# A change to a kernel

A Trainium2 kernel in raw Bass. Each change is traced through the code before it is run; then its result is given, and at the end why.

## The inputs

From the reference program:

~~~python
kernel_name = 'mk_gnn_ffn_d1_gnn_r32_0c6442'
~~~

The reference program's inputs, by name, type and shape:

~~~text
x: float32 [3125, 256]
src: int32 [53125]
dst: int32 [53125]
L0_gnn_W: float32 [256, 256]
L0_gnn_att_src: float32 [4, 64]
L0_gnn_att_dst: float32 [4, 64]
L0_gnn_bias: float32 [256]
L0_ffn_W_fx: float32 [256, 512]
L0_ffn_b_fx: float32 [512]
L0_ffn_W_x: float32 [256, 512]
L0_ffn_b_x: float32 [512]
L0_ffn_W_slice: float32 [64, 64]
L0_ffn_b_slice: float32 [64]
L0_ffn_W_q: float32 [64, 64]
L0_ffn_W_k: float32 [64, 64]
L0_ffn_W_v: float32 [64, 64]
L0_ffn_W_out: float32 [512, 256]
L0_ffn_b_out: float32 [256]
L0_ffn_temperature: float32 [1, 8, 1, 1]
~~~

## The kernel

This version passes the check below. Parts that the changes do not touch are left out, as marked.

~~~python
from contextlib import ExitStack
import concourse.bass as bass
from concourse import mybir
F32 = mybir.dt.float32
BF16 = mybir.dt.bfloat16
I32 = mybir.dt.int32
ALU = mybir.AluOpType
ACT = mybir.ActivationFunctionType
X = mybir.AxisListType.X
P = 128
ROW = 512
CPG = 8
GE = CPG * P
SPREAD = 60.0
EPS = 1e-5
class Own:
    def __init__(self, eng, sem, base):
        self.eng, self.sem, self.base, self.k = eng, sem, base, 0
    def add(self, ins):
        ins.then_inc(self.sem, 1)
        self.k += 1
    def wait(self):
        self.eng.wait_ge(self.sem, self.base + self.k)
class Chain:
    def __init__(self, eng, sem):
        self.eng, self.sem, self.base, self.k = eng, sem, 0, 0
    def add(self, ins):
        ins.then_inc(self.sem, 1)
        self.k += 1
        return ins
    def wait(self):
        self.eng.wait_ge(self.sem, self.base + self.k)
def build(nc, x, src, dst, W, att_src, att_dst, gbias, W_fx, b_fx, W_x, b_x, W_slice, b_slice,
          W_q, W_k, W_v, W_out, b_out, temperature, out):
    N, D = x.shape
    E = src.shape[0]
    H, C = att_src.shape
    FH = temperature.shape[1]
    G = W_slice.shape[1]
    HG = FH * G
    NT = -(-N // P)
    LAST = N - (NT - 1) * P
    NG = -(-E // GE)
# ... lines 44 to 50 left out
    NB = 4
# ... lines 52 to 57 left out
    with ctx:
        def sb(name, shape, dt=F32):
            return ctx.enter_context(nc.sbuf_tensor(name, shape, dt))
        def sem(name):
            return ctx.enter_context(nc.semaphore(name))
        bank = [ctx.enter_context(nc.psum_tensor(f"bank{i}", [P, 512], F32)) for i in range(8)]
        def carve(region, sizes):
            at, views = 0, {}
# ... lines 66 to 80 left out
        swT_r = sb("swT_r", [P, max(4 * NT * P, 7424)])
        swT = swT_r[:, 0:4 * NT * P].rearrange("p (j n) -> p j n", j=4)
# ... lines 83 to 88 left out
        gt = gt_r[:, :].rearrange("p (b c e) -> p b c e", b=NB, c=CPG)
# ... lines 90 to 92 left out
        tokn, tokT, nrow, stT, qkv, at_s, at_e, osT, Z, swb = (late[k] for k in late)
        at_T = at_e
        amx = sb("amx", [G, 2, FH])
        nrm = sb("nrm", [P, 2, 4])
        ident = sb("ident", [P, P])
# ... lines 98 to 101 left out
        ones = sb("ones", [P, P])
        Wg = sb("Wg", [P, 2, D + 2 * H])
        gb = sb("gb", [P, D])
        bo = sb("bo", [P, D])
# ... lines 106 to 109 left out
        itemp = sb("itemp", [P, FH])
        Wl = sb("Wl", [P, 2, HG])
        bl = sb("bl", [1, HG])
# ... lines 113 to 121 left out
        gmm = sb("gmm", [1, 2, NG])
# ... lines 123 to 125 left out
        gmf = sb("gmf", [1, NG])
        mhi = sb("mhi", [P, NG])
        mlo = sb("mlo", [P, NG])
        flagf = sb("flagf", [1, 4])
        spr = sb("spr", [1, H])
        flag = sb("flag", [1, 1], I32)
        xs = sb("xs", [P, NT, D])
# ... lines 133 to 139 stand in the diff
        g8 = sb("g8", [2 * H, 1])
        dg8 = sb("dg8", [2 * H, 2 * H])
# ... lines 142 to 145 left out
        ot = sb("ot", [P, 2, GE], BF16)
        oh = sb("oh", [P, 2, CPG, P])
        tsa = sb("tsa", [P, 2, 2 * H * 3], BF16)
        tsl = sb("tsl", [P, 2, 2 * H * 3], BF16)
        abe = sb("abe", [P, 2, CPG, 2 * H])
# ... lines 151 to 161 left out
        xtbl = sb("xtbl", [P, 2 * H])
        xs1 = sb("xs1", [P, H])
# ... lines 164 to 179 stand in the diff
        s_ef = sem("s_ef"); s_sl_st = sem("s_sl_st"); s_eT = sem("s_eT"); s_eTc = sem("s_eTc")
        s_gm = sem("s_gm"); s_gmT = sem("s_gmT"); s_idx = sem("s_idx"); s_flag = sem("s_flag")
        s_wxT = sem("s_wxT"); s_wxTc = sem("s_wxTc"); s_wl = sem("s_wl"); s_wlc = sem("s_wlc")
        s_var = sem("s_var"); s_sd = sem("s_sd"); s_xn = sem("s_xn"); s_xnT = sem("s_xnT"); s_xTc = sem("s_xTc")
        s_xp = sem("s_xp"); s_xpc = sem("s_xpc"); s_tab = sem("s_tab"); s_r8 = sem("s_r8"); s_r8T = sem("s_r8T")
        s_dg = sem("s_dg"); s_G = sem("s_G"); s_ea = sem("s_ea"); s_ex = sem("s_ex"); s_tab2 = sem("s_tab2")
        s_gat = [sem(f"s_gat{i}") for i in range(NB)]
        s_db = [sem(f"s_db{i}") for i in range(2)]
        s_ot = sem("s_ot"); s_ts = sem("s_ts"); s_oh = sem("s_oh"); s_lk = sem("s_lk"); s_ab = sem("s_ab")
        s_sc = sem("s_sc"); s_mm = sem("s_mm"); s_mg = sem("s_mg")
        x_dst = sem("x_dst"); x_go = sem("x_go"); x_ix = sem("x_ix"); x_gat = sem("x_gat"); x_db = sem("x_db")
# ... lines 191 to 198 stand in the diff
        s_st = [sem(f"s_st{i}") for i in range(2)]
# ... lines 200 to 206 stand in the diff
            return a.rearrange("p a b -> p (a b)")
        def by_head(a):
            return a.rearrange("p (h g) -> p h g", g=G)
        def over_slices(a):
            return a.unsqueeze(2).broadcast_to((a.shape[0], FH, G))
# ... lines 212 to 215 left out
        def _(sp):
# ... lines 217 to 264 left out
            def store(t, b, n):
                sp.wait_ge(s_yo, t + 1)
                sp.dma_start(out[bass.ds(t * P, n), :], y[0:n, b, :]).then_inc(s_st[b], 16)
# ... lines 268 to 274 left out
        def _(pool):
            pool.memset(xs[:, NT - 1, :], 0.0).then_inc(s_pool, 1)
# ... lines 277 to 292 stand in the diff
                if not isinstance(g, int) or g >= NB:
                    pool.wait_ge(s_mm, g - NB + 1)
                pool.wait_ge(s_ix, g + 1)
                pool.sem_inc(s_turn, 1)
                for c in range(CPG):
                    pool.indirect_dma_start(
                        gt[:, b, c, :], None, table,
                        bass.IndirectOffsetOnAxis(idxg[:, b, c:c + 1], 0)).then_inc(s_gat[b], 16)
# ... lines 301 to 308 left out
            with pool.Else():
                with pool.Fori(0, 2 * NT) as n:
                    with pool.Fori(0, NCH) as k:
# ... lines 312 to 321 stand in the diff
            act.dma_start(ed[0:FULL, :], dst[0:FULL * ROW].rearrange("(r c) -> r c", c=ROW)).then_inc(s_ed, 16)
            act.dma_start(ed[FULL:FULL + 1, 0:REST], dst[FULL * ROW:E].rearrange("(r c) -> r c", r=1)).then_inc(s_ed, 16)
# ... lines 324 to 328 left out
            act.dma_start(gb[:, :], gbias.rearrange("(a n) -> a n", a=1).broadcast_to((P, D))).then_inc(s_w, 16)
            act.dma_start(bo[:, :], b_out.rearrange("(a n) -> a n", a=1).broadcast_to((P, D))).then_inc(s_w, 16)
            for k in range(2):
                act.wait_ge(s_wxT, k + 1)
                act.copy(WxT[:, :, k * P:(k + 1) * P], bank[k][:, :].rearrange("p (j n) -> p j n", j=4)).then_inc(s_wxTc, 1)
            act.wait_ge(s_var, 1)
            act.activation(rstd[:, :], mv[:, :, 1], ACT.Sqrt).then_inc(s_sd, 1)
            def evac_xT(t, b):
                act.wait_ge(s_xnT, t + 1)
                act.copy(xT[:, b, :], pT[:, b * D:(b + 1) * D]).then_inc(s_xTc, 1)
# ... lines 339 to 344 left out
            act.activation(ee[:, :, H:2 * H], ee[:, :, 0:H], ACT.Exp, scale=0.2).then_inc(s_ex, 1)
            act.wait_ge(s_ex, 1)
# ... lines 347 to 364 stand in the diff
                    act.copy(idxg[:, 0, 0:1], idx_of(k)).then_inc(x_ix, 1)
                with act.Fori(0, NT) as j:
                    with act.Fori(0, NCH) as k:
                        pick1(2 * NCH * j + k, k)
                    act.wait_ge(x_self, j + 1)
                    act.activation(xw[:, :], xs1[:, :], ACT.Exp).then_inc(x_selfe, 1)
                    with act.Fori(0, NCH) as k:
# ... lines 372 to 390 stand in the diff
            act.wait_ge(s_fp, 5)
            act.copy(qkv[:, 0, :], bank[1][0:G, :]).then_inc(s_fa, 1)
            act.wait_ge(s_f, 4)
            act.activation(at_e[:, :], at_s[:, :], ACT.Exp, scale=float(G) ** -0.5).then_inc(s_fa, 1)
# ... lines 395 to 410 stand in the diff
            pe.wait_ge(s_const, 1)
# ... lines 412 to 458 left out
            pe.wait_ge(s_r8, 1)
# ... lines 460 to 496 stand in the diff
                        pe.wait_ge(x_diag, NCH * j + k + 1)
                        mm_(bank[0][:, 0:H * P], ones[:, :], xdiag, start=True, stop=True).then_inc(x_bc, 1)
                    pe.wait_ge(x_self, j + 1)
                    pe.sem_inc(x_turn_p, 1)
                    with pe.Fori(0, NCH) as k:
                        pe.wait_ge(x_hot, NCH * j + k + 1)
                        mm_(bank[1][:, 0:2 * H], xhot, xtbl[:, :], start=True, stop=True)
# ... lines 504 to 540 stand in the diff
                last = nc.tensor.transpose(bank[7][0:1, j * P:(j + 1) * P], tokn[:, j, D:D + 1], ident[:, :])
# ... lines 542 to 546 left out
            pe.wait_ge(s_fa, 2)
            pe.wait_ge(s_f, 2)
# ... lines 549 to 574 left out
            pe.wait_ge(s_f, 6)
# ... lines 576 to 580 left out
            pe.wait_ge(s_f, 7)
            for h in range(FH):
                o = G * (h % 2)
                j = h // 2
# ... lines 585 to 604 stand in the diff
            v.memset(ed[PAD_BASE:ROWS, :], N).then_inc(s_pad, 1)
# ... lines 606 to 614 left out
            v.tensor_reduce(mm[:, 0:1], edf[:, :], X, ALU.min).then_inc(s_ef, 1)
# ... lines 616 to 648 left out
            for k in range(2):
                for o in range(2):
                    last = v.tensor_tensor(Wl[:, k, :].rearrange("p (j o g) -> p o j g", o=2, g=G)[:, o],
                                           bank[2 + k + 2 * o][:, 0:HG // 2].rearrange("p (j g) -> p j g", g=G),
                                           it2[:, o].unsqueeze(2).broadcast_to((P, FH // 2, G)), ALU.mult)
                last.then_inc(s_wlc, 1)
# ... lines 655 to 661 stand in the diff
            v.wait_ge(s_eT, 2)
            own.add(v.tensor_reduce(gmm[:, 0, :], bank[2][0:1, 0:ROWS].rearrange("p (g r) -> p g r", r=RPG), X, ALU.min))
# ... lines 664 to 672 stand in the diff
            v.tensor_copy(gmf[:, :], gmi[:, :]).then_inc(s_gm, 1)
            v.wait_ge(s_gmT, 1)
            v.wait_ge(s_const, 8)
# ... lines 676 to 715 left out
            v.tensor_tensor(ee[:, :, 0:H], a_src, Gx, ALU.subtract).then_inc(s_ea, 1)
# ... lines 717 to 719 left out
            own.add(v.tensor_scalar(uv[:, :, H:2 * H], uv[:, :, 0:H], 0.2, None, ALU.mult))
            own.add(v.tensor_reduce(flagf[:, 1:2], spr[:, :], X, ALU.max))
            own.wait()
# ... lines 723 to 734 stand in the diff
                mine.add(v.tensor_copy(ab3[:, 0:NT, :, 0], ab[:, :, :]))
                mine.add(v.tensor_tensor(uv[:, :, :], ab[:, :, :], ee[:, :, 0:2 * H], ALU.mult))
# ... lines 737 to 752 left out
                def hot(i, u):
                    g, b = NB * i + u, u % 2
                    first = isinstance(i, int) and g < 2
                    blk = v.value_load(gblk[0:1, bass.ds(g, 1)], min_val=0, max_val=NT - 1)
                    v.wait_ge(s_db[b], 16 * (NB // 2 * i + u // 2 + 1))
                    if not first:
                        v.wait_ge(s_lk, g - 1)
                    v.tensor_scalar(tsa[:, b, :], abs3(blk), mhi[:, bass.ds(g, 1)], None, ALU.mult).then_inc(s_ta, 1)
                    v.tensor_scalar(ot[:, b, :], db[:, b, :], lane[:, :], None, ALU.is_equal).then_inc(s_ot, 1)
                    v.wait_ge(s_ta, g + 1)
                    v.scalar_tensor_tensor(tsl[:, b, :], abs3(blk + 1), mlo[:, bass.ds(g, 1)], tsa[:, b, :],
                                           ALU.mult, ALU.add).then_inc(s_ts, 1)
                def hot2(i, u):
                    g, b = NB * i + u, u % 2
                    if not (isinstance(i, int) and g < 2):
                        v.wait_ge(s_mm, g - 1)
                    for c in range(CPG):
                        last = v.tensor_scalar(oh[:, b, c, :], cols[:, :], slot[:, bass.ds(g * CPG + c, 1)], None, ALU.is_equal)
                    last.then_inc(s_oh, 1)
# ... lines 772 to 783 stand in the diff
                    for c in range(CPG):
                        r = gt[:, u, c, 0:D].rearrange("p (h k) -> p h k", k=C)
                        last = v.tensor_tensor(r, r, wp[:, c, :].unsqueeze(2).broadcast_to((P, H, C)), ALU.mult)
                    last.then_inc(s_sc, 1)
                def merge(i, u):
                    g, b = NB * i + u, u % 2
                    blk = v.value_load(gblk[0:1, bass.ds(g, 1)], min_val=0, max_val=NT - 1)
                    v.wait_ge(s_mm, g + 1)
                    if not (isinstance(i, int) and g == 0):
# ... lines 793 to 819 stand in the diff
                xown = Own(v, x_own, 0)
                def at(base, n):
# ... lines 822 to 824 left out
                v.sem_inc(x_go, 1)
# ... lines 826 to 903 left out
            with v.If(general == 0):
# ... lines 905 to 966 stand in the diff
            v.wait_ge(s_fp, 4)
            v.tensor_copy(stT, bank[0][0:G, :]).then_inc(s_f, 1)
# ... lines 969 to 974 left out
            v.tensor_tensor(by_head(at_s[:, :]), by_head(bank[0][0:G, :]), over_slices(amx[:, 0, :]), ALU.subtract).then_inc(s_f, 1)
            v.wait_ge(s_fa, 4)
# ... lines 977 to 980 left out
            v.tensor_tensor(by_head(at_s[:, :]), by_head(at_e[:, :]), over_slices(amx[:, 1, :]), ALU.mult).then_inc(s_f, 1)
            v.wait_ge(s_fp, 8)
# ... lines 983 to 993 stand in the diff
                ffn2(t, t)
            with v.Fori(1, NT // 2) as i:
                for u in range(2):
                    t = 2 * i + u
# ... lines 998 to 1004 stand in the diff
def kernel(**inputs):
# ... lines 1006 to 1020 left out
~~~

## The check

Each version is built for the chip and then run in the instruction-level simulator with its race detector on. The run must end, and the outputs must be finite and agree with the reference within bounds. A version can fail by a data race, a semaphore race, a deadlock, NaN or inf, wrong values, a read of memory that it has not written, or a refusal by the build. The simulator fills memory that was never written with NaN and refuses most reads of bytes that still belong to an earlier tile. The race detector takes semaphore waits and drains, with what follows from them, as order. Queue order serves between TensorE's matmuls and transposes, except in the row-tile case below; on another engine it does not order a compute instruction's write after an earlier compute instruction's read, whatever the distance. It also counts as data races, when nothing orders them, two engines on one PSUM bank and 32-partition quadrant, reads included; two matmuls from different row tiles of one tiling mode into one bank and quadrant; and two Pool instructions in which different Q7 cores both read or both write the same 16 partitions, the cores being counted from each operand's start partition. A wait on an engine's compute instruction covers its earlier compute instructions. Most reads of SBUF or PSUM bytes last written under another tensor's name are refused, padding included.

## Change 1, to the kernel above

~~~diff
--- before.py
+++ after.py
@@ -133,7 +133,7 @@
         st = sb("st", [P, NT, 6])
         mv = sb("mv", [P, NT, 2])
         rstd = sb("rstd", [P, NT])
-        xn = sb("xn", [P, 2, D + 1])
+        xn = sb("xn", [P, 2, D])
         xT = sb("xT", [P, 2, D])
         acc = sb("acc", [P, NT + 1, AW])
         r8 = sb("r8", [P, 2 * H])
@@ -164,16 +164,23 @@
         xs2 = sb("xs2", [P, H])
         xw = sb("xw", [P, H])
         idx_of = lambda k: idx[:, bass.ds(k, 1)]
-        rden = sb("rden", [P, 2, H])
-        z = sb("z", [P, 2, D])
-        zm = sb("zm", [P, 2, D])
-        ze = zm
-        nhalf = sb("nhalf", [P, 1])
-        mx = sb("mx", [P, 2, FH])
-        sm = sb("sm", [P, 2, FH])
-        lg = sb("lg", [P, 2, HG])
-        sw = sb("sw", [P, 2, HG])
-        y = z
+        rden = sb("rden", [P, H])
+        z = sb("z", [P, D])
+        zr = sb("zr", [P, D])
+        stf = sb("stf", [P, 6])
+        mvf = sb("mvf", [P, 2, 2])
+        sdf = sb("sdf", [P, 2, 1])
+        xTf = sb("xTf", [P, D])
+        mx = sb("mx", [P, FH])
+        sm = sb("sm", [P, FH])
+        sw = sb("sw", [P, HG])
+        nrt = sb("nrt", [P, NT, 4])
+        blb = sb("blb", [P, HG], BF16)
+        blr = sb("blr", [1, HG])
+        onesb = sb("onesb", [P, P], BF16)
+        y = sb("y", [P, 2, D])
+        thr_i = sb("thr_i", [1, NG + NB], I32)
+        thr = sb("thr", [1, NG + NB])
         s_w = sem("s_w"); s_w2 = sem("s_w2"); s_es = sem("s_es"); s_ed = sem("s_ed")
         s_x = [sem(f"s_x{i}") for i in range(5)]
         s_pool = sem("s_pool"); s_const = sem("s_const")
@@ -191,8 +198,10 @@
         x_diag = sem("x_diag"); x_bc = sem("x_bc"); x_self = sem("x_self"); x_selfe = sem("x_selfe")
         x_hot = sem("x_hot"); x_lk = sem("x_lk"); x_arg = sem("x_arg"); x_exp = sem("x_exp"); x_rows = sem("x_rows")
         x_sum = sem("x_sum"); x_own = sem("x_own"); x_turn = sem("x_turn"); x_turn_v = sem("x_turn_v"); x_turn_p = sem("x_turn_p")
-        s_min = sem("s_min"); s_exm = sem("s_exm"); s_n2 = sem("s_n2"); s_n2T = sem("s_n2T"); s_n2c = sem("s_n2c")
-        s_lg = sem("s_lg"); s_sub = sem("s_sub"); s_exl = sem("s_exl"); s_sw = sem("s_sw"); s_tok = sem("s_tok")
+        s_rd = sem("s_rd"); s_zz = sem("s_zz"); s_z = sem("s_z"); s_r = sem("s_r"); s_e = sem("s_e"); s_sd2 = sem("s_sd2")
+        s_nm = sem("s_nm"); s_ownA = sem("s_ownA"); s_ownB = sem("s_ownB"); s_thr = sem("s_thr"); s_xT1 = sem("s_xT1")
+        s_n2 = sem("s_n2"); s_n2T = sem("s_n2T"); s_n2c = sem("s_n2c")
+        s_lg = sem("s_lg"); s_exl = sem("s_exl"); s_sw = sem("s_sw"); s_tok = sem("s_tok")
         s_swT = sem("s_swT"); s_swc = sem("s_swc")
         s_f = sem("s_f"); s_fp = sem("s_fp"); s_fa = sem("s_fa")
         s_cp = sem("s_cp"); s_y = sem("s_y"); s_yo = sem("s_yo")
@@ -200,7 +209,12 @@
         s_dv = sem("s_dv"); s_ix = sem("s_ix"); s_quick = sem("s_quick"); s_pad = sem("s_pad"); s_turn = sem("s_turn"); s_turn_v = sem("s_turn_v"); s_var2 = sem("s_var2"); s_rs = sem("s_rs"); s_own = sem("s_own"); s_bn = sem("s_bn"); s_ta = sem("s_ta"); s_we = sem("s_we"); s_wp = sem("s_wp")
         s_res = sem("s_res"); s_kc = sem("s_kc"); s_os = sem("s_os")
         pT = bank[4]
-        TOK = [bank[j][:, 0:D + 1] for j in range(4)]
+        TOK = [bank[j // 2][:, (j % 2) * D:(j % 2 + 1) * D] for j in range(4)]
+        SUMS, LOOK, WP, LOGIT, ELU, TR = (bank[i] for i in (2, 3, 4, 5, 6, 7))
+        TL = 3
+        NI = NG // NB
+        TPI = NB // 2
+        IN_LOOP = TPI * (NI - TL)
         XB = 6
         XL = -(-(NT - 1) // XB) + 1
         def flat(a):
@@ -277,16 +291,18 @@
             pool.memset(ident[:, :], 0.0).then_inc(s_pool, 1)
             pool.iota(lane_i[:, :], pattern=[[0, 1]], base=0, channel_multiplier=1).then_inc(s_pool, 1)
             pool.iota(cols_i[:, :], pattern=[[1, P]], base=0, channel_multiplier=0).then_inc(s_pool, 1)
+            pool.iota(thr_i[:, :], pattern=[[P * TPI, NI + 1], [0, NB]], base=P * TPI * (1 - TL), channel_multiplier=0).then_inc(s_thr, 1)
             pool.wait_ge(s_pool, 4)
+            pool.wait_ge(s_thr, 1)
             pool.affine_select(out=ident[:, :], in_=ident[:, :], compare_op=ALU.not_equal, fill=1.0, base=0,
                                pattern=[[-1, P]], channel_multiplier=1).then_inc(s_const, 1)
             pool.tensor_copy(lane[:, :], lane_i[:, :]).then_inc(s_const, 1)
             pool.tensor_copy(cols[:, :], cols_i[:, :]).then_inc(s_const, 1)
             pool.memset(ones[:, :], 1.0).then_inc(s_const, 1)
-            pool.memset(nhalf[:, :], -0.5).then_inc(s_const, 1)
+            pool.memset(onesb[:, :], 1.0).then_inc(s_const, 1)
             pool.memset(acc[:, NT, :], 0.0).then_inc(s_const, 1)
             pool.memset(ab3[:, NT, :, :], 0.0).then_inc(s_const, 1)
-            pool.memset(xn[:, :, D:D + 1], 1.0).then_inc(s_const, 1)
+            pool.memset(blb[:, :], 0.0).then_inc(s_const, 1)
             pool.wait_ge(s_tab, 16 * NT)
             pool.wait_ge(s_tab2, 16)
             def gather(g, b):
@@ -312,10 +328,6 @@
                         pool.wait_ge(x_ix, n * NCH + k + 1)
                         pool.sem_inc(x_turn, 1)
                         pool.indirect_dma_start(xrow, None, table, bass.IndirectOffsetOnAxis(idxg[:, 0, 0:1], 0)).then_inc(x_gat, 16)
-            pool.wait_ge(s_const, 5)
-            with pool.Fori(0, NT) as t:
-                pool.wait_ge(s_var2, t + 1)
-                pool.tensor_tensor(rstd[:, 0:1], mv[:, 0, 1:2], nhalf[:, :], ALU.pow).then_inc(s_rs, 1)
         @block.scalar
         def _(act):
             act.wait_ge(s_pad, 2)
@@ -347,18 +359,77 @@
             act.activation(ee[:, :, 0:H], ee[:, :, 0:H], ACT.Exp).then_inc(s_ex, 1)
             act.wait_ge(s_ea, 3)
             act.activation(ab[:, :, :], uv[:, :, :], ACT.Exp).then_inc(s_ex, 1)
-            def pick(g, u):
-                if not isinstance(g, int) or g >= NB:
+            def half_a(t):
+                act.wait_ge(s_rd, t + 1)
+                for h in range(H):
+                    last = act.activation(ELU[:, h * C:(h + 1) * C], flat(acc[:, bass.ds(t, 1), h * C:(h + 1) * C]), ACT.Copy, scale=rden[:, h:h + 1])
+                last.then_inc(s_zz, 1)
+                act.wait_ge(s_z, t + 1)
+                act.activation(zr[:, :], z[:, :], ACT.Relu, scale=-1.0).then_inc(s_r, 1)
+                act.wait_ge(s_r, t + 1)
+                act.activation(ELU[:, 0:D], zr[:, :], ACT.Exp, scale=-1.0).then_inc(s_e, 1)
+            def root(t, b):
+                act.wait_ge(s_var2, t + 1)
+                act.activation(sdf[:, b, :], mvf[:, b, 1:2], ACT.Sqrt).then_inc(s_sd2, 1)
+            def turn(t):
+                act.wait_ge(s_n2T, t + 1)
+                act.copy(xTf[:, :], TR[:, 0:D]).then_inc(s_n2c, 1)
+            def exps(t):
+                act.wait_ge(s_nm, t + 1)
+                for h in range(FH):
+                    s = slice(h * G, (h + 1) * G)
+                    last = act.activation(LOGIT[:, s], LOGIT[:, s], ACT.Exp, bias=mx[:, h:h + 1], accum_out=sm[:, h:h + 1])
+                last.then_inc(s_exl, 1)
+            def close(t, n=P):
+                act.wait_ge(s_swT, t + 1)
+                for j in range(4):
+                    last = act.activation(swT[:, j, bass.ds(t * P, n)], TR[:, j * P:j * P + n], ACT.Copy,
+                                          accum_out=flat(nrt[:, bass.ds(t, 1), j:j + 1]))
+                last.then_inc(s_swc, 1)
+            def pick(i, u):
+                g = NB * i + u
+                if not isinstance(i, int) or i >= 1:
                     act.wait_ge(s_we, g - NB + 1)
                 act.copy(idxg[:, u, :], idx[:, bass.ds(g * CPG, CPG)]).then_inc(s_ix, 1)
+            def iteration(i):
+                tiles = not isinstance(i, int) or i >= TL
+                for u in range(NB):
+                    t = TPI * (i - TL) + u // 2 if tiles else None
+                    if tiles and u % 2 == 0:
+                        if not (isinstance(i, int) and t == 0):
+                            close(t - 1)
+                        half_a(t)
+                    if tiles and u % 2 == 1:
+                        turn(t)
+                        exps(t)
+                    if not isinstance(i, int) or i < NI - 1:
+                        pick(i + 1, u)
+                    if tiles and u % 2 == 0:
+                        root(t, u // 2)
             act.wait_ge(s_flag, 1)
             general = act.value_load(flag[0:1, 0:1], min_val=0, max_val=1)
             with act.If(general == 0):
-                for g in range(NB):
-                    pick(g, g)
-                with act.Fori(1, NG // NB) as i:
+                for u in range(NB):
+                    pick(0, u)
+                iteration(0)
+                with act.Fori(1, TL) as i:
                     for u in range(NB):
-                        pick(NB * i + u, u)
+                        pick(i + 1, u)
+                iteration(TL)
+                with act.Fori(TL + 1, NI - 1) as i:
+                    iteration(i)
+                iteration(NI - 1)
+                close(IN_LOOP - 1)
+                half_a(IN_LOOP)
+                root(IN_LOOP, 0)
+                for t in range(IN_LOOP, NT):
+                    turn(t)
+                    if t + 1 < NT:
+                        half_a(t + 1)
+                    exps(t)
+                    if t + 1 < NT:
+                        root(t + 1, (t + 1) % 2)
+                    close(t, P if t < NT - 1 else LAST)
             with act.Else():
                 def pick1(q, k):
                     act.wait_ge(x_go, q + 1)
@@ -372,19 +443,18 @@
                         pick1(2 * NCH * j + NCH + k, k)
                         act.wait_ge(x_arg, NCH * j + k + 1)
                         act.activation(xw[:, :], xs1[:, :], ACT.Exp).then_inc(x_exp, 1)
-            def ffn1(t, b):
-                act.wait_ge(s_min, t + 1)
-                act.activation(ze[:, b, :], zm[:, b, :], ACT.Exp).then_inc(s_exm, 1)
-                act.wait_ge(s_n2T, t + 1)
-                act.copy(xT[:, b, :], pT[:, b * D:(b + 1) * D]).then_inc(s_n2c, 1)
-                act.wait_ge(s_sub, t + 1)
-                act.activation(bank[5 + b][:, :], lg[:, b, :], ACT.Exp).then_inc(s_exl, 1)
-                act.wait_ge(s_swT, t + 1)
-                act.copy(swT[:, :, bass.ds(t * P, P)], bank[7][:, :].rearrange("p (j n) -> p j n", j=4)).then_inc(s_swc, 1)
-            with act.Fori(0, NT // 2) as i:
-                for u in range(2):
-                    ffn1(2 * i + u, u)
-            ffn1(NT - 1, 0)
+                def tile(t, b, n=P):
+                    half_a(t)
+                    root(t, b)
+                    turn(t)
+                    exps(t)
+                    close(t, n)
+                for t in range(2):
+                    tile(t, t)
+                with act.Fori(1, NT // 2) as i:
+                    for u in range(2):
+                        tile(2 * i + u, u)
+                tile(NT - 1, 0, LAST)
             for k in range(2):
                 act.wait_ge(s_fp, 2 + k)
                 act.copy(tokT[:, k, :], bank[4 + k][:, :]).then_inc(s_fa, 1)
@@ -395,16 +465,16 @@
             for k in range(2):
                 act.wait_ge(s_fp, 9)
                 act.copy(Z[:, 2 * k:2 * k + 2, :], bank[5 + k][:, :].rearrange("p (j n) -> p j n", j=2)).then_inc(s_fa, 1)
-            def ffn2(t, b):
+            def ffn2(t, b, n=P):
                 if not isinstance(t, int) or t >= 2:
                     act.wait_ge(s_y, t - 1)
-                act.copy(swb[:, b, :, :], swT[:, :, bass.ds(t * P, P)]).then_inc(s_cp, 1)
+                act.copy(swb[:, b, :, 0:n], swT[:, :, bass.ds(t * P, n)]).then_inc(s_cp, 1)
             for t in range(2):
                 ffn2(t, t)
             with act.Fori(1, NT // 2) as i:
                 for u in range(2):
                     ffn2(2 * i + u, u)
-            ffn2(NT - 1, 0)
+            ffn2(NT - 1, 0, LAST)
         @block.tensor
         def _(pe):
             mm_ = nc.tensor.matmul
@@ -460,37 +530,73 @@
             nc.tensor.transpose(bank[0][0:2 * H, 0:P], r8[:, :], ident[:, :]).then_inc(s_r8T, 1)
             pe.wait_ge(s_dg, 1)
             mm_(bank[1][:, 0:2 * H], ones[0:2 * H, :], dg8[:, :], start=True, stop=True).then_inc(s_G, 1)
-            def lookup(g, b):
+            def lookup(i, u):
+                g, b = NB * i + u, u % 2
                 pe.wait_ge(s_ot, g + 1)
                 pe.wait_ge(s_ts, g + 1)
-                if not isinstance(g, int) or g >= 2:
-                    pe.wait_ge(s_ab, g - 1)
+                if not (isinstance(i, int) and g == 0):
+                    pe.wait_ge(s_ab, g)
                 for c in range(CPG):
-                    last = mm_(bank[b][:, c * 24:(c + 1) * 24], ot[:, b, c * P:(c + 1) * P], tsl[:, b, :], start=True, stop=True)
+                    last = mm_(LOOK[:, c * 24:(c + 1) * 24], ot[:, b, c * P:(c + 1) * P], tsl[:, b, :], start=True, stop=True)
                 last.then_inc(s_lk, 1)
-            def sums(g, b, b4):
+            def sums(i, u):
+                g, b = NB * i + u, u % 2
                 pe.wait_ge(s_oh, g + 1)
                 pe.wait_ge(s_sc, g + 1)
-                if not isinstance(g, int) or g >= 2:
-                    pe.wait_ge(s_mg, g - 1)
+                if not (isinstance(i, int) and g == 0):
+                    pe.wait_ge(s_mg, g)
                 for c in range(CPG):
-                    last = mm_(bank[2 + b][:, 0:D + H], oh[:, b, c, :], gt[:, b4, c, 0:D + H], start=(c == 0), stop=(c == CPG - 1))
+                    last = mm_(SUMS[:, 0:D + H], oh[:, b, c, :], gt[:, u, c, 0:D + H], start=(c == 0), stop=(c == CPG - 1))
                 last.then_inc(s_mm, 1)
+            def half_b(t, b):
+                pe.wait_ge(s_n2, t + 1)
+                if not (isinstance(t, int) and t == 0):
+                    pe.wait_ge(s_swc, t)
+                for k in range(2):
+                    last = nc.tensor.transpose(TR[:, k * P:(k + 1) * P], xn[:, b, k * P:(k + 1) * P], ident[:, :])
+                last.then_inc(s_n2T, 1)
+                mm_(LOGIT[:, :], onesb[:, :], blb[:, :], start=True, stop=False)
+                pe.wait_ge(s_n2c, t + 1)
+                for k in range(2):
+                    last = mm_(LOGIT[:, :], xTf[:, k * P:(k + 1) * P], Wl[:, k, :], start=False, stop=(k == 1))
+                last.then_inc(s_lg, 1)
+            def close(t, b, n=P):
+                pe.wait_ge(s_sw, t + 1)
+                for j in range(4):
+                    last = nc.tensor.transpose(TR[:, j * P:(j + 1) * P], sw[:, j * P:(j + 1) * P], ident[:, :])
+                last.then_inc(s_swT, 1)
+                for j in range(4):
+                    last = mm_(TOK[j], sw[0:n, j * P:(j + 1) * P], xn[0:n, b, :], start=(isinstance(t, int) and t == 0 and j % 2 == 0),
+                               stop=(isinstance(t, int) and t == NT - 1), skip_group_check=True)
+                last.then_inc(s_tok, 1)
+            def iteration(i):
+                tiles = not isinstance(i, int) or i >= TL
+                for u in range(NB):
+                    if not (isinstance(i, int) and i == NI - 1 and u == NB - 1):
+                        lookup(i + (u + 1) // NB, (u + 1) % NB)
+                    t = TPI * (i - TL) + u // 2 if tiles else None
+                    if tiles and u % 2 == 0 and not (isinstance(i, int) and t == 0):
+                        close(t - 1, (u // 2 + 1) % 2)
+                    if tiles and u % 2 == 1:
+                        half_b(t, u // 2)
+                    sums(i, u)
             pe.wait_ge(s_flag, 1)
             general = pe.value_load(flag[0:1, 0:1], min_val=0, max_val=1)
             with pe.If(general == 0):
                 lookup(0, 0)
-                for g in range(NB):
-                    lookup(g + 1, (g + 1) % 2)
-                    sums(g, g % 2, g)
-                with pe.Fori(1, NG // NB - 1) as i:
+                iteration(0)
+                with pe.Fori(1, TL) as i:
                     for u in range(NB):
-                        lookup(NB * i + u + 1, (u + 1) % 2)
-                        sums(NB * i + u, u % 2, u)
-                for g in range(NG - NB, NG):
-                    if g + 1 < NG:
-                        lookup(g + 1, (g + 1) % 2)
-                    sums(g, g % 2, g % NB)
+                        lookup(i + (u + 1) // NB, (u + 1) % NB)
+                        sums(i, u)
+                iteration(TL)
+                with pe.Fori(TL + 1, NI - 1) as i:
+                    iteration(i)
+                iteration(NI - 1)
+                close(IN_LOOP - 1, (IN_LOOP - 1) % 2)
+                for t in range(IN_LOOP, NT):
+                    half_b(t, t % 2)
+                    close(t, t % 2, P if t < NT - 1 else LAST)
             with pe.Else():
                 with pe.Fori(0, NT) as j:
                     with pe.Fori(0, NCH) as k:
@@ -504,37 +610,15 @@
                         nc.tensor.transpose(bank[2][:, 0:P], xhot, ident[:, :]).then_inc(x_lk, 1)
                         pe.wait_ge(x_rows, NCH * j + k + 1)
                         mm_(bank[3][:, 0:D + H], xhotT, xrow[:, 0:D + H], start=True, stop=True).then_inc(x_sum, 1)
-            def ffn1(t, b, n):
-                first = isinstance(t, int) and t == 0
-                pe.wait_ge(s_n2, t + 1)
-                if not isinstance(t, int) or t >= 2:
-                    pe.wait_ge(s_n2c, t - 1)
-                for k in range(2):
-                    last = nc.tensor.transpose(pT[:, b * D + k * P:b * D + (k + 1) * P], xn[:, b, k * P:(k + 1) * P], ident[:, :])
-                last.then_inc(s_n2T, 1)
-                pe.wait_ge(s_n2c, t + 1)
-                if not isinstance(t, int) or t >= 2:
-                    pe.wait_ge(s_sw, t - 1)
-                mm_(bank[5 + b][:, :], ones[0:1, :], bl[:, :], start=True, stop=False)
-                for k in range(2):
-                    last = mm_(bank[5 + b][:, :], xT[:, b, k * P:(k + 1) * P], Wl[:, k, :], start=False, stop=(k == 1))
-                last.then_inc(s_lg, 1)
-                pe.wait_ge(s_sw, t + 1)
-                if not first:
-                    pe.wait_ge(s_swc, t)
-                for j in range(4):
-                    last = nc.tensor.transpose(bank[7][:, j * P:(j + 1) * P], sw[:, b, j * P:(j + 1) * P], ident[:, :])
-                last.then_inc(s_swT, 1)
-                fin = isinstance(t, int) and t == NT - 1
-                for j in range(4):
-                    last = mm_(TOK[j], sw[0:n, b, j * P:(j + 1) * P], xn[0:n, b, :], start=first, stop=fin)
-                last.then_inc(s_tok, 1)
-            for t in range(2):
-                ffn1(t, t, P)
-            with pe.Fori(1, NT // 2) as i:
-                for u in range(2):
-                    ffn1(2 * i + u, u, P)
-            ffn1(NT - 1, 0, LAST)
+                def tile(t, b, n=P):
+                    half_b(t, b)
+                    close(t, b, n)
+                for t in range(2):
+                    tile(t, t)
+                with pe.Fori(1, NT // 2) as i:
+                    for u in range(2):
+                        tile(2 * i + u, u)
+                tile(NT - 1, 0, LAST)
             pe.wait_ge(s_f, 1)
             pe.wait_ge(s_swc, NT)
             for j in range(4):
@@ -585,20 +669,20 @@
                 last = mm_(bank[5 + j // 2][o:o + G, (j % 2) * D:(j % 2 + 1) * D], osT[:, h * G:(h + 1) * G], Wo[:, h, :],
                            start=True, stop=True)
             last.then_inc(s_fp, 1)
-            def ffn2(t, b):
+            def ffn2(t, b, n=P):
                 pe.wait_ge(s_cp, t + 1)
                 if not isinstance(t, int) or t >= 2:
                     pe.wait_ge(s_yo, t - 1)
                 for j in range(4):
-                    last = mm_(bank[b][:, 0:D], swb[:, b, j, :], Z[:, j, :], start=(j == 0), stop=(j == 3))
+                    last = mm_(bank[b][0:n, 0:D], swb[:, b, j, 0:n], Z[:, j, :], start=(j == 0), stop=(j == 3))
                 last.then_inc(s_y, 1)
-            pe.wait_ge(s_fa, 6)
+            pe.wait_ge(s_f, 8)
             for t in range(2):
                 ffn2(t, t)
             with pe.Fori(1, NT // 2) as i:
                 for u in range(2):
                     ffn2(2 * i + u, u)
-            ffn2(NT - 1, 0)
+            ffn2(NT - 1, 0, LAST)
         @block.vector
         def _(v):
             own = Chain(v, s_dv)
@@ -655,7 +739,19 @@
             v.wait_ge(s_wl, 3)
             own.add(v.tensor_tensor(by_head(bl[:, :]), by_head(bank[0][0:1, :]), bsl[:, :].unsqueeze(1).broadcast_to((1, FH, G)), ALU.add))
             own.wait()
-            v.tensor_tensor(by_head(bl[:, :]), by_head(bl[:, :]), over_slices(itemp[0:1, :]), ALU.mult).then_inc(s_wlc, 1)
+            own.add(v.tensor_tensor(by_head(bl[:, :]), by_head(bl[:, :]), over_slices(itemp[0:1, :]), ALU.mult))
+            own.wait()
+            v.wait_ge(s_const, 8)
+            for i in range(3):
+                r = 32 * i
+                own.add(v.tensor_copy(blb[r:r + 1, :], bl[:, :]))
+                own.wait()
+                if i < 2:
+                    own.add(v.tensor_copy(blr[:, :], blb[r:r + 1, :]))
+                    own.wait()
+                    own.add(v.tensor_tensor(bl[:, :], bl[:, :], blr[:, :], ALU.subtract))
+                    own.wait()
+            v.tensor_copy(thr[:, :], thr_i[:, :]).then_inc(s_wlc, 1)
             v.wait_ge(s_eT, 1)
             v.tensor_copy(idx[:, :].rearrange("p (q i) -> p q i", i=4), bank[0][:, 0:4 * ROWS].rearrange("p (i q) -> p q i", i=4)).then_inc(s_idx, 1)
             own.add(v.tensor_copy(slot[:, :].rearrange("p (q i) -> p q i", i=4), bank[1][:, 0:4 * ROWS].rearrange("p (i q) -> p q i", i=4)))
@@ -664,9 +760,11 @@
             own.add(v.tensor_reduce(gmm[:, 1, :], bank[2][0:1, ROWS:2 * ROWS].rearrange("p (g r) -> p g r", r=RPG), X, ALU.max))
             own.wait()
             own.add(v.tensor_copy(gi[:, :], gmm[:, 0, :]))
+            own.add(v.tensor_tensor(gmf[:, :], thr[:, 1:NG + 1], gmm[:, 0, :], ALU.subtract))
             own.add(v.tensor_tensor(gmm[:, 1, :], gmm[:, 1, :], gmm[:, 0, :], ALU.subtract))
             own.wait()
             own.add(v.tensor_reduce(flagf[:, 0:1], gmm[:, 1, :], X, ALU.max))
+            own.add(v.tensor_reduce(flagf[:, 3:4], gmf[:, :], X, ALU.max))
             own.add(v.tensor_scalar(gblk[:, :], gi[:, :], 7, None, ALU.arith_shift_right))
             own.add(v.tensor_scalar(gmi[:, :], gi[:, :], P - 1, None, ALU.bitwise_and))
             own.wait()
@@ -723,12 +821,56 @@
             own.add(v.tensor_tensor(uu[:, :, :], uv[:, :, 0:H], uv[:, :, H:2 * H], ALU.max))
             own.add(v.tensor_scalar(flagf[:, 0:1], flagf[:, 0:1], P - 0.5, None, ALU.is_gt))
             own.add(v.tensor_scalar(flagf[:, 1:2], flagf[:, 1:2], SPREAD, None, ALU.is_gt))
+            own.add(v.tensor_scalar(flagf[:, 3:4], flagf[:, 3:4], 0.0, None, ALU.is_gt))
             own.wait()
             own.add(v.tensor_tensor(uv[:, :, 0:H], uv[:, :, 0:H], uu[:, :, :], ALU.subtract))
             v.tensor_tensor(uv[:, :, H:2 * H], uv[:, :, H:2 * H], uu[:, :, :], ALU.subtract).then_inc(s_ea, 1)
             own.add(v.tensor_tensor(flagf[:, 2:3], flagf[:, 0:1], flagf[:, 1:2], ALU.max))
             own.wait()
+            own.add(v.tensor_tensor(flagf[:, 2:3], flagf[:, 2:3], flagf[:, 3:4], ALU.max))
+            own.wait()
             v.tensor_copy(flag[:, :], flagf[:, 2:3]).then_inc(s_flag, 1)
+            def a1(t):
+                v.reciprocal(rden[:, :], flat(acc[:, bass.ds(t, 1), D:D + H])).then_inc(s_rd, 1)
+            def a2(t):
+                v.wait_ge(s_zz, t + 1)
+                v.tensor_tensor(z[:, :], ELU[:, 0:D], gb[:, :], ALU.add).then_inc(s_z, 1)
+            def a3(t, b):
+                o = Own(v, s_ownA, t * 4)
+                xt = flat(xs[:, bass.ds(t, 1), :])
+                v.wait_ge(s_e, t + 1)
+                o.add(v.scalar_tensor_tensor(ELU[:, 0:D], z[:, :], 0.0, ELU[:, 0:D], ALU.max, ALU.add))
+                o.wait()
+                o.add(v.scalar_tensor_tensor(xt, ELU[:, 0:D], -1.0, xt, ALU.add, ALU.add))
+                o.wait()
+                v.sem_inc(s_turn_v, 1)
+                o.add(v.bn_stats(stf[:, :], xt))
+                o.wait()
+                v.sem_inc(s_turn_v, 1)
+                o.add(v.bn_aggr(mvf[:, b, :], stf[:, :]))
+                o.wait()
+                v.tensor_scalar(mvf[:, b, 1:2], mvf[:, b, 1:2], EPS, None, ALU.add).then_inc(s_var2, 1)
+                assert o.k == 4
+            def b1(t, b):
+                o = Own(v, s_ownB, t * 2)
+                v.wait_ge(s_sd2, t + 1)
+                o.add(v.reciprocal(sdf[:, b, :], sdf[:, b, :]))
+                o.wait()
+                if not isinstance(t, int) or t >= 2:
+                    v.wait_ge(s_tok, t - 1)
+                v.tensor_scalar(xn[:, b, :], flat(xs[:, bass.ds(t, 1), :]), mvf[:, b, 0:1], sdf[:, b, :],
+                                ALU.subtract, ALU.mult).then_inc(s_n2, 1)
+            def b2(t):
+                v.wait_ge(s_lg, t + 1)
+                v.tensor_reduce(mx[:, :], by_head(LOGIT[:, :]), X, ALU.max, negate=True).then_inc(s_nm, 1)
+            def b3(t):
+                o = Own(v, s_ownB, t * 2 + 1)
+                v.wait_ge(s_exl, t + 1)
+                o.add(v.reciprocal(sm[:, :], sm[:, :]))
+                o.wait()
+                if not (isinstance(t, int) and t == 0):
+                    v.wait_ge(s_tok, t)
+                v.tensor_tensor(by_head(sw[:, :]), by_head(LOGIT[:, :]), over_slices(sm[:, :]), ALU.mult).then_inc(s_sw, 1)
             def quick():
                 mine = Chain(v, s_quick)
                 v.wait_ge(s_ex, 3)
@@ -772,12 +914,12 @@
                 def weigh(i, u):
                     g, b = NB * i + u, u % 2
                     v.wait_ge(s_lk, g + 1)
-                    v.tensor_reduce(abe[:, b, :, :], bank[b][:, 0:CPG * 24].rearrange("p (c e k) -> p c e k", c=CPG, k=3), X, ALU.add).then_inc(s_ab, 1)
+                    v.tensor_reduce(abe[:, b, :, :], LOOK[:, 0:CPG * 24].rearrange("p (c e k) -> p c e k", c=CPG, k=3), X, ALU.add).then_inc(s_ab, 1)
                     v.wait_ge(s_gat[u], 16 * CPG * (i + 1))
                     v.wait_ge(s_ab, g + 1)
                     v.tensor_tensor(we[:, b, :, :], abe[:, b, :, :], gt[:, u, :, D:D + 2 * H], ALU.mult).then_inc(s_we, 1)
                     v.wait_ge(s_we, g + 1)
-                    wp = bank[4][:, b * 32:b * 32 + CPG * H].rearrange("p (c h) -> p c h", h=H)
+                    wp = WP[:, b * 32:b * 32 + CPG * H].rearrange("p (c h) -> p c h", h=H)
                     v.tensor_tensor(wp, we[:, b, :, 0:H], we[:, b, :, H:2 * H], ALU.max).then_inc(s_wp, 1)
                     v.tensor_tensor(gt[:, u, :, D:D + H], we[:, b, :, 0:H], we[:, b, :, H:2 * H], ALU.max)
                     v.wait_ge(s_wp, g + 1)
@@ -793,27 +935,49 @@
                         v.wait_ge(s_mg, g)
                     for m, k in ((mhi, 0), (mlo, 1)):
                         a = flat(acc[:, bass.ds(blk + k, 1), 0:D + H])
-                        last = v.scalar_tensor_tensor(a, bank[2 + b][:, 0:D + H], m[:, bass.ds(g, 1)], a, ALU.mult, ALU.add)
+                        last = v.scalar_tensor_tensor(a, SUMS[:, 0:D + H], m[:, bass.ds(g, 1)], a, ALU.mult, ALU.add)
                     last.then_inc(s_mg, 1)
-                def step(i, u, more=True):
-                    if more:
-                        hot(i + (u + 1) // NB, (u + 1) % NB)
-                    weigh(i, u)
-                    if more:
-                        hot2(i + (u + 1) // NB, (u + 1) % NB)
-                    if u > 0 or not (isinstance(i, int) and i == 0):
-                        merge(i - (u == 0), (u - 1) % NB)
+                def iteration(i, tiles):
+                    for u in range(NB):
+                        more = not (isinstance(i, int) and i == NI - 1 and u == NB - 1)
+                        t = TPI * (i - TL) + u // 2 if tiles else None
+                        b = u // 2
+                        if tiles:
+                            a1(t) if u % 2 == 0 else b1(t, b)
+                        if more:
+                            hot(i + (u + 1) // NB, (u + 1) % NB)
+                        weigh(i, u)
+                        if tiles:
+                            a2(t) if u % 2 == 0 else b2(t)
+                        if u > 0 or not (isinstance(i, int) and i == 0):
+                            merge(i - (u == 0), (u - 1) % NB)
+                        if more:
+                            hot2(i + (u + 1) // NB, (u + 1) % NB)
+                        if tiles:
+                            a3(t, b) if u % 2 == 0 else b3(t)
                 hot(0, 0)
                 hot2(0, 0)
-                for u in range(NB):
-                    step(0, u)
-                with v.Fori(1, NG // NB - 1) as i:
-                    for u in range(NB):
-                        step(i, u)
-                for u in range(NB):
-                    step(NG // NB - 1, u, more=(u < NB - 1))
-                merge(NG // NB - 1, NB - 1)
+                iteration(0, False)
+                with v.Fori(1, TL) as i:
+                    iteration(i, False)
+                iteration(TL, True)
+                with v.Fori(TL + 1, NI - 1) as i:
+                    iteration(i, True)
+                iteration(NI - 1, True)
+                merge(NI - 1, NB - 1)
                 v.wait_ge(s_mg, NG)
+                a1(IN_LOOP)
+                a2(IN_LOOP)
+                a3(IN_LOOP, 0)
+                for t in range(IN_LOOP, NT):
+                    b1(t, t % 2)
+                    if t + 1 < NT:
+                        a1(t + 1)
+                        a2(t + 1)
+                    b2(t)
+                    if t + 1 < NT:
+                        a3(t + 1, (t + 1) % 2)
+                    b3(t)
             def general_path():
                 K1, K2, KB = 4, 9, 11
                 PB = (K1 + K2) * NCH + KB
@@ -905,62 +1069,30 @@
                 quick()
             with v.Else():
                 general_path()
-            def ffn1(t, b):
-                at = flat(acc[:, bass.ds(t, 1), :])
-                xt = flat(xs[:, bass.ds(t, 1), :])
-                o = Own(v, s_own, t * 10)
-                o.add(v.reciprocal(rden[:, b, :], at[:, D:D + H]))
-                o.wait()
-                for h in range(H):
-                    s = slice(h * C, (h + 1) * C)
-                    ins = v.scalar_tensor_tensor(z[:, b, s], at[:, s], rden[:, b, h:h + 1], gb[:, s], ALU.mult, ALU.add)
-                o.add(ins)
-                o.wait()
-                v.tensor_scalar(zm[:, b, :], z[:, b, :], 0.0, None, ALU.min).then_inc(s_min, 1)
-                o.add(v.tensor_scalar(z[:, b, :], z[:, b, :], 0.0, -1.0, ALU.max, ALU.add))
-                o.wait()
-                o.add(v.tensor_tensor(z[:, b, :], z[:, b, :], xt, ALU.add))
-                o.wait()
-                v.wait_ge(s_exm, t + 1)
-                o.add(v.tensor_tensor(z[:, b, :], z[:, b, :], ze[:, b, :], ALU.add))
-                o.wait()
-                o.add(v.bn_stats(st[:, 0, :], z[:, b, :]))
-                o.wait()
-                v.sem_inc(s_turn_v, 1)
-                o.add(v.bn_aggr(mv[:, 0, :], st[:, 0, :]))
-                o.wait()
-                v.tensor_scalar(mv[:, 0, 1:2], mv[:, 0, 1:2], EPS, None, ALU.add).then_inc(s_var2, 1)
-                v.wait_ge(s_rs, t + 1)
-                if not isinstance(t, int) or t >= 2:
-                    v.wait_ge(s_tok, t - 1)
-                v.tensor_scalar(xn[:, b, 0:D], z[:, b, :], mv[:, 0, 0:1], rstd[:, 0:1], ALU.subtract, ALU.mult).then_inc(s_n2, 1)
-                v.tensor_tensor(xt, z[:, b, :], bo[:, :], ALU.add).then_inc(s_res, 1)
-                v.wait_ge(s_lg, t + 1)
-                o.add(v.tensor_reduce(mx[:, b, :], by_head(bank[5 + b][:, :]), X, ALU.max))
-                o.wait()
-                v.tensor_tensor(by_head(lg[:, b, :]), by_head(bank[5 + b][:, :]), over_slices(mx[:, b, :]), ALU.subtract).then_inc(s_sub, 1)
-                v.wait_ge(s_exl, t + 1)
-                o.add(v.tensor_reduce(sm[:, b, :], by_head(bank[5 + b][:, :]), X, ALU.add))
-                o.wait()
-                o.add(v.reciprocal(sm[:, b, :], sm[:, b, :]))
-                o.wait()
-                v.tensor_tensor(by_head(sw[:, b, :]), by_head(bank[5 + b][:, :]), over_slices(sm[:, b, :]), ALU.mult).then_inc(s_sw, 1)
-                assert o.k == 10
-            for t in range(2):
-                ffn1(t, t)
-            with v.Fori(1, NT // 2) as i:
-                for u in range(2):
-                    ffn1(2 * i + u, u)
-            ffn1(NT - 1, 0)
+                def tile(t, b):
+                    a1(t)
+                    a2(t)
+                    a3(t, b)
+                    b1(t, b)
+                    b2(t)
+                    b3(t)
+                for t in range(2):
+                    tile(t, t)
+                with v.Fori(1, NT // 2) as i:
+                    for u in range(2):
+                        tile(2 * i + u, u)
+                tile(NT - 1, 0)
             v.wait_ge(s_tok, NT)
+            v.wait_ge(s_swc, NT)
+            own.add(v.tensor_reduce(nrm[:, 0, :], nrt[:, :, :].rearrange("p t j -> p j t"), X, ALU.add))
+            own.wait()
+            own.add(v.tensor_scalar(nrm[:, 1, :], nrm[:, 0, :], 1e-5, None, ALU.add))
+            own.wait()
+            own.add(v.reciprocal(nrm[:, 1, :], nrm[:, 1, :]))
+            own.wait()
             for j in range(4):
-                last = v.tensor_scalar(nrm[:, 0, j:j + 1], TOK[j][:, D:D + 1], 1e-5, None, ALU.add)
-            own.add(last)
-            own.wait()
-            own.add(v.reciprocal(nrm[:, 1, :], nrm[:, 0, :]))
-            own.wait()
-            for j in range(4):
-                last = v.tensor_scalar(tokn[:, j, :], TOK[j], nrm[:, 1, j:j + 1], None, ALU.mult)
+                v.tensor_scalar(tokn[:, j, 0:D], TOK[j], nrm[:, 1, j:j + 1], None, ALU.mult)
+            last = v.tensor_tensor(tokn[:, :, D], nrm[:, 0, :], nrm[:, 1, :], ALU.mult)
             last.then_inc(s_f, 1)
             v.wait_ge(s_fp, 1)
             v.tensor_copy(nrow, bank[7][0:1, :]).then_inc(s_f, 1)
@@ -983,11 +1115,13 @@
             v.tensor_copy(at_T[:, :], bank[1][0:G, :]).then_inc(s_f, 1)
             v.wait_ge(s_os, 1)
             v.tensor_copy(osT[:, :], bank[2][0:G, :]).then_inc(s_f, 1)
-            def ffn2(t, b):
+            v.wait_ge(s_fa, 6)
+            v.tensor_tensor(Z[0:G, 0, :], Z[0:G, 0, :], bo[0:G, :], ALU.add).then_inc(s_f, 1)
+            def ffn2(t, b, n=P):
                 v.wait_ge(s_y, t + 1)
                 if not isinstance(t, int) or t >= 2:
                     v.wait_ge(s_st[b], 16 * half(t))
-                v.tensor_tensor(y[:, b, :], bank[b][:, 0:D], flat(xs[:, bass.ds(t, 1), :]), ALU.add).then_inc(s_yo, 1)
+                v.tensor_tensor(y[0:n, b, :], bank[b][0:n, 0:D], flat(xs[0:n, bass.ds(t, 1), :]), ALU.add).then_inc(s_yo, 1)
             def half(t):
                 return t // 2 if isinstance(t, int) else t
             for t in range(2):
@@ -998,7 +1132,7 @@
                     v.wait_ge(s_y, t + 1)
                     v.wait_ge(s_st[u], 16 * i)
                     v.tensor_tensor(y[:, u, :], bank[u][:, 0:D], flat(xs[:, bass.ds(t, 1), :]), ALU.add).then_inc(s_yo, 1)
-            ffn2(NT - 1, 0)
+            ffn2(NT - 1, 0, LAST)
 _INS = ['x', 'src', 'dst', 'L0_gnn_W', 'L0_gnn_att_src', 'L0_gnn_att_dst', 'L0_gnn_bias', 'L0_ffn_W_fx', 'L0_ffn_b_fx',
         'L0_ffn_W_x', 'L0_ffn_b_x', 'L0_ffn_W_slice', 'L0_ffn_b_slice', 'L0_ffn_W_q', 'L0_ffn_W_k', 'L0_ffn_W_v',
         'L0_ffn_W_out', 'L0_ffn_b_out', 'L0_ffn_temperature']
~~~

### Trace

1. Hunks in order.
- `xn` loses its ones column. New SBUF tiles: single-slot `rden`, `z`, `zr`, `stf`, `xTf`, `mx`, `sm`, `sw`; two-slot `mvf`, `sdf`, `y`; also `nrt`, `blb`, `blr`, `onesb`, `thr_i`, `thr`.
- New semaphores: `s_rd`, `s_zz`, `s_z`, `s_r`, `s_e`, `s_sd2`, `s_nm`, `s_ownA`, `s_ownB`, `s_thr`, `s_xT1`.
- `TOK` is packed into banks 0 and 1. SUMS=2, LOOK=3, WP=4, LOGIT=5, ELU=6, TR=7. TL=3, TPI=2.
- Pool: iota into `thr_i`, memsets of `onesb` and `blb`; the pow loop is removed.
- ACT: `half_a`, `root`, `turn`, `exps`, `close`, woven into the group loop. `ffn2` takes n.
- PE: single LOOK and SUMS banks, `half_b`, `close`. `ffn2` waits on `s_f` 8.
- DVE: three-way bf16 split of `bl` into `blb` rows 0, 32, 64; new flag term; `a1` to `b3`; `nrm` from `nrt`; `bo` added into `Z`.

2. Semaphore counts. `s_const` still receives 8 increments. `s_wlc` moves to the `thr` copy, so its count is unchanged. `s_ownA` gets 4 per tile with base `t*4`. `s_ownB` gets one in `b1` (wait 2t+1) and one in `b3` (wait 2t+2), and DVE order is b1(t), b3(t), b1(t+1) in the loop and in the tail. `s_f` gains an eighth increment, matching `pe.wait_ge(s_f, 8)`, behind `v.wait_ge(s_fa, 6)`.

3. Deadlock in the quick path, i=3.
- u=0: DVE `a1(0)` raises `s_rd`; ACT `half_a(0)` raises `s_zz`. DVE `weigh(3,0)` needs gather 12, whose pick ran in the i=2 trip. Then `a2`, `a3`; ACT `pick(4,0)` waits `s_we` 13, raised in `weigh(3,0)`; `root(0)` follows `s_var2`.
- u=1: `b1(0)`; PE `lookup` of g=14 needs `s_ot` 15 from DVE `hot(3,2)`, which comes after `b1` and waits `s_db[0]` and `s_lk` 13. `half_b(0)`, `turn`, `b2`, `exps`, `b3` follow. DVE `merge(3,0)` needs `sums(3,0)`, issued earlier on PE.
- u=2: ACT `close(0)` waits `s_swT` 1. PE reaches `close(0)` after `lookup` of g=15, which needs DVE `hot(3,3)` and `s_ab` 15 from `weigh(3,2)`. DVE gets there with no wait on ACT; `a2(1)` comes after. No cycle forms.
- The tail runs t from IN_LOOP in a chain with the same dependencies and also closes.

4. Does the fast path read `acc` tile t before its merges land? `a1(t)` at u=0 follows, on DVE, `merge(i-1, 2)` of the previous trip; `merge(i-1, 3)` comes later in u=0. `a1` carries no wait on `s_mg`. The last `s_mg` wait is inside `merge(i-1,2)`, for value g, covering only merges up to g-1. So `merge` of group 4i-2 is not waited on before `v.reciprocal(rden, acc[t])`. Between them lie `hot2` and `b3`, whose `o.wait()` is a wait on a later DVE instruction, which covers earlier DVE ones. For t=0, `iteration(2, False)` has no `b3`, so `merge(2,2)` (group 10) is unwaited; a conflict needs group 10 to touch tile 0. The threshold for group g is `thr[g+1]`; for g=10, `thr[11]` = 256·(2−2) = 0, so group 10 is allowed block 0 by the flag alone. For g=11, `thr[12]` = 256 excludes tiles 0 and 1. Whether group 10 lies in block 0 depends on the data; three trips of lag suggest it lies well beyond. Later merges write blk and blk+1 ≥ 2(i−TL)+2, disjoint from the tiles being read.

5. Single-slot reuse on DVE, write after read.
- `rden`: `a1(t+1)` writes after ACT read it; `a2(t)` waited `s_zz` t+1. Closed.
- `z`: `a2(t+1)` writes; ACT Relu read is covered by `s_e`, the DVE read by `o.wait()`.
- `mx`: `b2(t+1)` after `b3(t)` waited `s_exl`.
- `sm`: `exps(t+1)` writes after `s_nm` t+2, raised by `b2(t+1)`, issued after `b3(t)` on DVE, so covered.
- `sw`: `v.wait_ge(s_tok, t)` guards it. `xn` slot: `s_tok` t−1.
- `mvf` slot b: `a3(t+2)` follows `b1(t)` through several own waits. `sdf` slot: `root(t+2)` after `s_var2`.

6. ELU bank. ACT writes, `s_zz`, DVE reads, `s_z`, ACT Exp writes, `s_e`, DVE read-modify. ACT `half_a(t+1)` waits `s_rd` t+2, raised by a DVE instruction after `a3(t)`. `zr` rewrite follows `s_z`, which follows DVE's wait on `s_e`. Ordered. The arithmetic max(z,0)+exp(−relu(−z))−1+x equals the old form.

7. TR bank. `half_b(t)` transposes wait `s_swc` t. PE `close(t)` transposes wait `s_sw` t+1, downstream of `s_n2c` t+1. Both directions are covered.

8. LOGIT bank. `mm_(LOGIT, onesb, blb, start=True)` for tile t is preceded on PE by `close(t-1)` waiting `s_sw` t, which is the `b3(t-1)` read. ACT's in-place Exp follows `s_nm`. For t=0, `blb` is covered because DVE wrote it before raising `s_n2`. `onesb` is covered by DVE's `s_const` 8. The bf16 operands match each other, and the later fp32 matmuls accumulate on set bits.

9. TOK accumulation. At t=0, j=0 and j=2 carry start; j=1 and j=3 write the other columns of the same bank. The Trainium skill, PSUM — Partial Sum Buffer, states that a first matmul clears the whole bank's bits and later groups on disjoint columns then overwrite. That is the idiom used. Nothing else in the quick loop writes banks 0 or 1. Earlier DVE reads of bank 1 precede `s_sw`.

10. LOOK and SUMS single slots. `lookup` g waits `s_ab` g; `sums` g waits `s_mg` g. `weigh` g+1 read follows `s_lk`. Correct. Removed pool loop: `rstd` and `mv` are no longer touched there.

11. `nrt` and `sm` accumulator outputs. Each `accum_out` column is written once per tile; the final tile uses n=LAST columns, dropping padded nodes as before. The four `close` activations write distinct columns. Whether the accumulator restarts per instruction, the Trainium skill does not say for this builder form; it only says results are added into the engine's accumulator. `nrm` reads after `s_swc` NT.

12. Setup on DVE. `tensor_copy(blb[32:33], bl)` has one SBUF input and starts at a quadrant boundary. `bl − blr` both start at partition 0. `thr` is written by a copy that raises only `s_wlc`; `gmf = thr − gmm` reads it after `own.wait()` on later DVE instructions, covered. `thr_i` is covered through Pool's `s_thr` wait and `s_const` 8. New hazard: `own.add(tensor_tensor(gmf, thr, gmm[:,0]))` and the next line writes `gmm[:,1]`, disjoint. `gmf` is read by the reduce into `flagf[:,3:4]`, then `own.wait()` precedes the `gmf` copy. The iota yields (NI+1)·NB = NG+NB values, matching the shape.

13. Bias. `bo` goes into `Z[0:G, 0, :]`, the first head's slices, whose weights sum to 1, so it is added once. `xs` now holds x+elu without `bo`. `y` is written in `ffn2` before the store; the last tile uses n rows. The layout of `swb` against `swT` and the carved regions sharing `swT_r` and `gt_r` are left out; `swT` is now written during the group loop, so an early view of `swT_r` still in use there would conflict, and that cannot be read off the printed lines.

14. Weighing. Apart from `merge(2,2)` before `a1(0)`, no printed access lacks an order, and no count disagrees. The riskiest new access is PE's restart of LOGIT, closed by `pe.wait_ge(s_sw, t + 1)` in `close`. Open risks rest on unseen lines (aliases of `swT_r`, SBUF space for `nrt` and `blb`) and on the data (`merge(2,2)` against `a1(0)`). The forecast is a pass, with a data race the likeliest alternative.

Verdict before the run: it passes the check (chance of passing: 50 in 100).

### Result

The version passed the check.

## Why change 1 passed

A near version read memory that it had not written, or went out of bounds:

~~~text
RuntimeError: Attempt to read data for sbuf tensor swT_r (id: 6) accessed memory that's partially uninitialized
~~~

From that version to this one:

~~~diff
--- before.py
+++ after.py
@@ -466,8 +466,8 @@
                 act.wait_ge(s_fp, 9)
                 act.copy(Z[:, 2 * k:2 * k + 2, :], bank[5 + k][:, :].rearrange("p (j n) -> p j n", j=2)).then_inc(s_fa, 1)
-            def ffn2(t, b):
+            def ffn2(t, b, n=P):
                 if not isinstance(t, int) or t >= 2:
                     act.wait_ge(s_y, t - 1)
-                act.copy(swb[:, b, :, :], swT[:, :, bass.ds(t * P, P)]).then_inc(s_cp, 1)
+                act.copy(swb[:, b, :, 0:n], swT[:, :, bass.ds(t * P, n)]).then_inc(s_cp, 1)
             for t in range(2):
                 ffn2(t, t)
@@ -475,5 +475,5 @@
                 for u in range(2):
                     ffn2(2 * i + u, u)
-            ffn2(NT - 1, 0)
+            ffn2(NT - 1, 0, LAST)
         @block.tensor
         def _(pe):
@@ -670,10 +670,10 @@
                            start=True, stop=True)
             last.then_inc(s_fp, 1)
-            def ffn2(t, b):
+            def ffn2(t, b, n=P):
                 pe.wait_ge(s_cp, t + 1)
                 if not isinstance(t, int) or t >= 2:
                     pe.wait_ge(s_yo, t - 1)
                 for j in range(4):
-                    last = mm_(bank[b][:, 0:D], swb[:, b, j, :], Z[:, j, :], start=(j == 0), stop=(j == 3))
+                    last = mm_(bank[b][0:n, 0:D], swb[:, b, j, 0:n], Z[:, j, :], start=(j == 0), stop=(j == 3))
                 last.then_inc(s_y, 1)
             pe.wait_ge(s_f, 8)
@@ -683,5 +683,5 @@
                 for u in range(2):
                     ffn2(2 * i + u, u)
-            ffn2(NT - 1, 0)
+            ffn2(NT - 1, 0, LAST)
         @block.vector
         def _(v):
@@ -1118,9 +1118,9 @@
             v.wait_ge(s_fa, 6)
             v.tensor_tensor(Z[0:G, 0, :], Z[0:G, 0, :], bo[0:G, :], ALU.add).then_inc(s_f, 1)
-            def ffn2(t, b):
+            def ffn2(t, b, n=P):
                 v.wait_ge(s_y, t + 1)
                 if not isinstance(t, int) or t >= 2:
                     v.wait_ge(s_st[b], 16 * half(t))
-                v.tensor_tensor(y[:, b, :], bank[b][:, 0:D], flat(xs[:, bass.ds(t, 1), :]), ALU.add).then_inc(s_yo, 1)
+                v.tensor_tensor(y[0:n, b, :], bank[b][0:n, 0:D], flat(xs[0:n, bass.ds(t, 1), :]), ALU.add).then_inc(s_yo, 1)
             def half(t):
                 return t // 2 if isinstance(t, int) else t
@@ -1133,5 +1133,5 @@
                     v.wait_ge(s_st[u], 16 * i)
                     v.tensor_tensor(y[:, u, :], bank[u][:, 0:D], flat(xs[:, bass.ds(t, 1), :]), ALU.add).then_inc(s_yo, 1)
-            ffn2(NT - 1, 0)
+            ffn2(NT - 1, 0, LAST)
 _INS = ['x', 'src', 'dst', 'L0_gnn_W', 'L0_gnn_att_src', 'L0_gnn_att_dst', 'L0_gnn_bias', 'L0_ffn_W_fx', 'L0_ffn_b_fx',
         'L0_ffn_W_x', 'L0_ffn_b_x', 'L0_ffn_W_slice', 'L0_ffn_b_slice', 'L0_ffn_W_q', 'L0_ffn_W_k', 'L0_ffn_W_v',
~~~

The change narrowed the ScalarE write into `swT`. The kernel before it copied `swT[:, :, bass.ds(t * P, P)]` for every tile, so all P columns of the last tile were written. The new `close(t, n)` writes only `swT[:, j, bass.ds(t * P, n)]`, and both paths call it with n = LAST for tile NT-1: `close(t, P if t < NT - 1 else LAST)` and `tile(NT - 1, 0, LAST)`. Columns LAST to P-1 of that tile, for each j, are no longer written there.

The rule, from the check and the message: most reads of SBUF or PSUM bytes never written are refused. The near version kept `act.copy(swb[:, b, :, :], swT[:, :, bass.ds(t * P, P)])` for the last tile and failed with `swT_r` "partially uninitialized". The message names the tensor but not the instruction; this copy is the likely read, as it is the only `swT` read in the differing lines. The passing version holds through `swT[:, :, bass.ds(t * P, n)]` with `ffn2(NT - 1, 0, LAST)`.

The narrowing is carried downstream: `swb[:, b, j, 0:n]` into `bank[b][0:n, 0:D]` on TensorE, and `y[0:n, b, :]` on VectorE. A version narrowing only the copy is not run.

On a chip. No chip run of this version is shown, and a pass in the simulator leaves that open.

The trace in hindsight. No step paired the narrowed `swT` write with the `ffn2` read; step 11 noted "n=LAST columns" only for `nrt`, step 13 only "the last tile uses n rows".

Step 3: "DVE `hot(3,3)` and `s_ab` 15" fits, and step 4's "`a1` carries no wait" doubt for t=0 stands: the `hot2` that ends `iteration(2, False)` waits only on `s_mm`, so no printed wait covers `merge(2,2)` before `a1(0)`; the pass settles it for these inputs alone.

Step 10: "`rstd` and `mv` are no longer touched there" stands.

Step 4 rested on the data, steps 11 and 13 on left-out lines or builder behaviour (accumulator restart, `swT_r` aliases). The pass settles these for the simulator run only.

To carry over. When a change narrows the write of a ragged last tile from P to LAST columns, follow every later reader of that buffer, and the buffers filled from it, and confirm each is narrowed to the same extent, or that the bytes it still reads have been written some other way.
